# A change to a kernel

A Trainium2 kernel in raw Bass. Each change is traced through the code before it is run; then its result is given, and at the end why.

## The inputs

From the reference program:

~~~python
kernel_name = 'mk_audio_tower_d2_tok_audfeat768_r4_2b9d48'
~~~

The reference program's inputs, by name, type and shape:

~~~text
x: float32 [64, 256, 192]
L0_tok_w: float32 [192, 192]
L0_attn_time_decay: float32 [192]
L0_attn_time_first: float32 [192]
L0_attn_time_mix_k: float32 [1, 1, 192]
L0_attn_time_mix_v: float32 [1, 1, 192]
L0_attn_time_mix_r: float32 [1, 1, 192]
L0_attn_Wk: float32 [192, 192]
L0_attn_Wv: float32 [192, 192]
L0_attn_Wr: float32 [192, 192]
L0_attn_Wo: float32 [192, 192]
L0_ffn_in_weight: float32 [768, 192]
L0_ffn_in_bias: float32 [768]
L0_ffn_out_weight: float32 [768, 192]
L1_attn_Wq: float32 [192, 192]
L1_attn_Wk: float32 [192, 192]
L1_attn_bk: float32 [192]
L1_attn_Wv: float32 [192, 192]
L1_attn_bv: float32 [192]
L1_attn_gq: float32 [192]
L1_attn_gk: float32 [192]
L1_attn_Wo: float32 [192, 192]
L1_attn_bo: float32 [192]
L1_ffn_router_w: float32 [8, 192]
L1_ffn_w1: float32 [8, 192, 768]
L1_ffn_b1: float32 [8, 768]
L1_ffn_w2: float32 [8, 768, 192]
L1_ffn_b2: float32 [8, 192]
~~~

## The kernel

This version passes the check below. Parts that the changes do not touch are left out, as marked.

~~~python
from contextlib import ExitStack
import concourse.bass as bass
from concourse import mybir
ALU = mybir.AluOpType
ACT = mybir.ActivationFunctionType
AX = mybir.AxisListType
F32 = mybir.dt.float32
F32R = mybir.dt.float32r
BF16 = mybir.dt.bfloat16
U32 = mybir.dt.uint32
I32 = mybir.dt.int32
P = 128
EPS = 1e-5
STATE_FLOOR = -1e38
Z_CAP = 60.0
class Chain:
    def __init__(self, engine, sem, per_round):
        self.engine, self.sem, self.per_round = engine, sem, per_round
    def begin(self, r, n=0):
        self.base, self.n = r * self.per_round, n
    def link(self, ins, alone=None):
        self.n += 1
        ins.then_inc(self.sem, 1)
        self.engine.wait_ge(self.sem, self.base + self.n)
        if alone:
            alone(self.engine)
    def end(self):
        assert self.n == self.per_round, (self.n, self.per_round)
def build_tower(nc, a, out):
    NB, T2, C = a["x"].shape
    T = T2 // 2
    F = a["L0_ffn_upT"].shape[1]
    E = a["L1_ffn_routerT"].shape[1]
    HEADS, HD = 12, C // 12
    KC, CL = 2, C - P
    G = 4
    NG = NB // G
    N = G * T
    SEG, M = G + G // 2, N + N // 2
    SIDES = ((slice(0, G), slice(0, N)), (slice(G, SEG), slice(N, M)))
    FM = F // P
    HJ, HC = 4, HEADS // 4
    ET = 512
    ES = ET // P
    REGION = NB * T + ET
    NF, EH = NB * T * 2 // ET, ET // 2
    NT = NF + E - 1
    MAXT = NB * T // ET
    EARLY = 4
    NFU, NU = NF - EARLY, NT - EARLY
    HB, LB = 2, 4
    CH = 128
    INFO = 8
    ROW = INFO + C + CL
    assert T == P and N == 512 and 2 * CL == P and NT > 2 * LB and EARLY == LB
    seen = N * (NG - 1)
    assert 2 * seen >= E * 3 * ET and seen >= (E - 1) * ET
    rows_in = nc.dram_tensor("expert_rows_in", (E * REGION + ET, ROW), F32).ap()
    total = out.rearrange("b p c -> (b p) c")
    b1_columns = nc.dram_tensor("b1_columns", (E * P, FM), F32).ap()
    with ExitStack() as ctx:
        def sb(name, shape, dt=F32):
            return ctx.enter_context(nc.sbuf_tensor(name, shape, dt))
        ps = ctx.enter_context(nc.psum_tensor("ps", [P, 8, 512], F32))
# ... lines 65 to 71 left out
        def sg(name, shape, dt=F32):
            return towers.enter_context(nc.sbuf_tensor(name, shape, dt))
# ... lines 74 to 99 left out
        def flat(n):
            return buf[n][:, :]
        def steps(n):
            return buf[n][:, :].rearrange("p (s t) -> p s t", t=T)
# ... lines 104 to 128 left out
        before = sg("before", [P, P], BF16)
# ... lines 130 to 188 left out
        most = sg("most", [P, 2])
        most_off = sg("most_off", [1, EARLY])
        taken = sg("taken", [P, 2, E])
        n_seen = sg("n_seen", [P, E])
# ... lines 193 to 227 left out
        def ring(depth, name, shape, dt=F32):
            return [sb(f"{name}{b}", shape, dt) for b in range(depth)]
# ... lines 230 to 235 left out
        x_lo = ring(HB, "x_lo", [P, ET], F32R)
        eb1 = ring(LB, "eb1", [P, FM])
        eb2 = ring(LB, "eb2", [P, C])
        etoken = ring(LB, "etoken", [P, ES], U32)
        eweight = ring(LB, "eweight", [P, ES])
        first_is = ring(LB, "first_is", [P, ES])
        ex = ring(LB, "ex", [P, ES, ROW])
        h_full = sb("h_full", [P, FM, ET])
        h_hi, h_lo = [], []
# ... lines 245 to 266 left out
        S = {n: ctx.enter_context(nc.semaphore(n)) for n in names}
        e_w1 = [ctx.enter_context(nc.semaphore(f"e_w1_{b}")) for b in range(HB)]
        e_w2 = [ctx.enter_context(nc.semaphore(f"e_w2_{b}")) for b in range(HB)]
        e_bias = [ctx.enter_context(nc.semaphore(f"e_bias{b}")) for b in range(LB)]
        N_LOADS, SP_LOADS = 42, 33
        RESULT_LINKS = 2
        W1_LOADS, BIAS_LOADS = 3, 2
        e_rows_in = [ctx.enter_context(nc.semaphore(f"e_rows_in{b}")) for b in range(LB)]
        block = ctx.enter_context(nc.Block())
        def stand_alone(engine):
            engine.sem_inc(S["passed"], 1)
        def filling(g):
            return isinstance(g, int) and g < 3
        def fill_round(i):
            return isinstance(i, int) and 0 <= i < 3
        def after_fill(i):
            return isinstance(i, int) and i == 3
        def wkv_banks(g):
            if not filling(g):
                return dict(r=0, k=0, v=0)
            return dict(r=4, k=0, v=6) if g < 2 else dict(r=6, k=0, v=0)
        def queries_bank(t):
            return ps[:, 7 if t == 0 else 3, 0:HC * P]
        def stages(i):
            if isinstance(i, int):
                return [i - n if 0 <= i - n < NG else None for n in range(-1, 5)]
            return [i - n for n in range(-1, 5)]
        def rounds(engine, round_):
            for i in range(-1, 5):
                round_(i)
            with engine.Fori(5, NG - 1) as i:
                round_(i)
            for i in range(NG - 1, NG + 4):
                round_(i)
        def expert_steps(engine, step, first):
            for j in range(first, LB):
                step((j // LB, j % LB))
            whole = (NF - 2) // LB
            with engine.Fori(1, whole) as i:
                for u in range(LB):
                    step((i, u))
            for j in range(whole * LB, NT + 1):
                step((j // LB, j % LB))
        def shift(t, d):
            i, u = t
            i, u = i + (u + d) // LB, (u + d) % LB
            if isinstance(i, int) and not 0 <= LB * i + u < NT:
                return None
            return (i, u)
        def number(t):
            return LB * t[0] + t[1]
        def uses(t):
            kept = 1 if t[1] % HB == 0 and at_least(t, HB) else 0
            return (LB // HB) * t[0] + t[1] // HB + 1 - kept
        def splits(t, d=0):
            n = number(t) + d
            return n if not isinstance(t[0], int) or n >= HB else n + 1
        def at_least(t, n):
            return not isinstance(t[0], int) or number(t) >= n
        def last_round(i):
            return isinstance(i, int) and i == NG + 2
        def early(j):
            return (j // LB, j % LB)
        def rows_bank(t):
            return 2 if at_least(t, 1) else 0
        def subtiles(t):
            return ES if not isinstance(t[0], int) or number(t) < NF else ES // 2
        def rows_of(t):
            return subtiles(t) * P
        def added(t, d):
            j = number(t) + d + 1
            if not isinstance(t[0], int):
                return 16 * ES * j
            return 16 * (ES * min(j, NF) + ES // 2 * max(j - NF, 0))
        def chunked(w, ap):
            return [(w[:, 0], ap[0:P]), (w[:, 1], ap[CL:C])]
        def paired(w, ap):
            return [(w[:, 0], ap[0:P]), (w[0:CL, 1], ap[P:C]), (w[CL:P, 1], ap[P:C])]
        def compact(bank):
            return ps[:, bank:bank + 2, :].rearrange("p b n -> p (b n)")[:, 2 * N - M:2 * N]
        def row(ap):
            return ap.rearrange("(o n) -> o n", o=1)
        @block.sync
        def _(sp):
            x_view = a["x"].rearrange("b (t two) c -> t b (two c)", two=2)
            sp.dma_start(xt[:, :, :], x_view[:, 0:G, :]).then_inc(S["x_loaded"], 16)
            for dst, src in chunked(w_tok, a["L0_tok_w"]):
                sp.dma_start(dst, src).then_inc(S["tok_in"], 16)
            loads = [
                *paired(w_r, a["L0_attn_WrT"]),
                *paired(w_k, a["L0_attn_WkT"]),
                *paired(w_v, a["L0_attn_WvT"]),
                *paired(w_o, a["L0_attn_WoT"]),
            ]
            for dst, src in loads:
                sp.dma_start(dst, src).then_inc(S["weights_in"], 16)
            half = C // 2
            loads += [
                (chan[0:half, :, 0], a["L0_chan"][:, :, 0]),
                (chan[half:P, :, 0], a["L0_chan"][0:P - half, :, 1]),
                (chan[0:CL, :, 1], a["L0_chan"][P - half:half, :, 1]),
                (chan[CL:P, :, 1], a["L0_chan"][P - half:half, :, 1]),
            ]
            for dst, src in loads[-4:]:
                sp.dma_start(dst, src, allow_slow_non_contiguous=True).then_inc(S["weights_in"], 16)
            later = [
                *chunked(w_qkv[:, :, 0, 0:C], a["L1_attn_WqT"]),
                *chunked(w_qkv[:, :, 1, 0:C], a["L1_attn_WkT"]),
                *chunked(w_qkv[:, :, :, C:C + C // 2],
                         a["L1_attn_WvT"].rearrange("p (two c) -> p two c", two=2)),
            ]
            bv = row(a["L1_attn_bv"]).to_broadcast([P, C])
            later += [(b_raw[:, 0:C // 2], bv[:, 0:C // 2]),
                      (b_raw[:, C // 2:C // 2 + C], row(a["L1_attn_bk"]).to_broadcast([P, C])),
                      (b_raw[:, C // 2 + C:2 * C], bv[:, C // 2:C])]
            for dst, src in later:
                sp.dma_start(dst, src).then_inc(S["weights_in"], 16)
            gaps = []
            for n, name in enumerate(("L1_attn_gq", "L1_attn_gk")):
                heads_in = a[name].rearrange("(c j d) -> j d c", j=HJ, d=HD)
                gaps += [(gam[32 * j:32 * j + HD, n, :], heads_in[j]) for j in range(HJ)]
            sp.wait_ge(S["gaps_zeroed"], 1)
            for dst, src in gaps:
                sp.dma_start(dst, src, allow_slow_non_contiguous=True).then_inc(S["weights_in"], 16)
            sp.dma_start(b1_rows, a["L1_ffn_b1"].rearrange("e (m p) -> (e m) p", p=P)).then_inc(S["b1_in"], 16)
            assert len(loads) + len(later) + len(gaps) == SP_LOADS, (len(loads), len(later), len(gaps))
            def load_x(g):
                sp.wait_ge(S["a_stats"], g)
                sp.dma_start(xt[:, :, :], x_view[:, bass.ds(g * G, G), :]).then_inc(S["x_loaded"], 16)
            total_view = total.rearrange("(b p) c -> p b c", p=T)
            def store_h(g):
                sp.wait_ge(S["hF_ready"], G * (g + 1))
                sp.dma_start(total_view[:, bass.ds(g * G, G), :], resC[:, :, :]).then_inc(S["h_stored"], 16)
            def keep_h(g):
                sp.wait_ge(S["a_stats"], g + 1)
                if not isinstance(g, int) or g > 0:
                    sp.wait_ge(S["hB_ready"], g)
                sp.dma_start(hA_kept[:, :, :], hA[:, :, :]).then_inc(S["h_kept"], 16)
            load_x(1)
            keep_h(0)
            load_x(2)
            keep_h(1)
            load_x(3)
            keep_h(2)
            with sp.Fori(3, NG - 1) as i:
                load_x(i + 1)
                keep_h(i)
                store_h(i - 3)
            keep_h(NG - 1)
            store_h(NG - 4)
            store_h(NG - 3)
            store_h(NG - 2)
            sp.wait_ge(S["pad_tile_ready"], 1)
            sp.dma_start(rows_in[E * REGION:E * REGION + ET, :].rearrange("(p s) c -> p s c", s=ES),
                         pad_tile).then_inc(S["pads_stored"], 16)
            def load_rows(t):
                j, u = number(t), t[1]
                if at_least(t, LB):
                    sp.wait_ge(S["e_picked"], j - LB + 1)
                    sp.wait_ge(S["e_xT_psum"], j - LB + 1)
                at = sp.value_load(tile_row[0:1, bass.ds(j, 1)], min_val=0, max_val=E * REGION)
                sp.dma_start(ex[u][:, 0:subtiles(t), :],
                             rows_in[bass.ds(at, rows_of(t)), :].rearrange("(p s) c -> p s c", s=subtiles(t)))\
                    .then_inc(e_rows_in[u], 16)
            def expert(t):
                return sp.value_load(tile_exp[0:1, bass.ds(number(t), 1)], min_val=0, max_val=E - 1)
            def biases_of(t, e):
                u = t[1]
                if at_least(t, LB):
                    sp.wait_ge(S["e_y"], number(t) - LB + 1)
                sp.dma_start(eb1[u][:, :], b1_columns[bass.ds(e * P, P), :]).then_inc(e_bias[u], 16)
                sp.dma_start(eb2[u][:, :], a["L1_ffn_b2"][bass.ds(e, 1), :].to_broadcast([P, C]))\
                    .then_inc(e_bias[u], 16)
            def load_biases(t):
                biases_of(t, expert(t))
            def load_weights(t):
                j, b = number(t), t[1] % HB
                e = expert(t)
                w1 = a["L1_ffn_w1"]
                if at_least(t, HB):
                    sp.wait_ge(S["w_low"], splits(t, -HB))
                sp.dma_start(w1_raw[b][:, 0, :], w1[bass.ds(e * C, CH), :]).then_inc(e_w1[b], 16)
                for half in range(2):
                    sp.dma_start(w1_raw[b][half * CL:(half + 1) * CL, 1, :],
                                 w1[bass.ds(e * C + CH, CL), :]).then_inc(e_w1[b], 16)
                biases_of(t, e)
                if at_least(t, HB):
                    sp.wait_ge(S["w2_split"], splits(t, -HB))
                sp.dma_start(w2_raw[b][:, :, :],
                             a["L1_ffn_w2"][bass.ds(e * F, F), :].rearrange("(m p) n -> p m n", p=P))\
                    .then_inc(e_w2[b], 16)
            def e_step(t):
                if shift(t, 0):
                    load_rows(t)
                    load_weights(t)
            sp.wait_ge(S["first_ready"], 1)
            sp.wait_ge(S["b1_stored"], 16)
            load_weights(early(0))
            sp.wait_ge(S["scattered"], 16 * 2 * G * (NG - 1))
            load_rows(early(0))
            load_rows(early(1))
            load_weights(early(1))
            load_rows(early(2))
            load_rows(early(3))
            load_biases(early(2))
            store_h(NG - 1)
            load_weights(early(3))
            sp.wait_ge(S["pads_ready"], 1)
            for e in range(E):
                at = sp.value_load(pad_row[0:1, e:e + 1], min_val=e * REGION, max_val=(e + 1) * REGION - ET)
                sp.dma_start(rows_in[bass.ds(at, ET), :].rearrange("(p s) c -> p s c", s=ES),
                             pad_tile).then_inc(S["pads_stored"], 16)
            sp.wait_ge(S["pads_stored"], 16 * (E + 1))
            sp.wait_ge(S["scattered"], 16 * 2 * G * NG)
            sp.wait_ge(S["table_ready"], 1)
            expert_steps(sp, e_step, EARLY)
            sp.wait_ge(S["e_added"], added((0, NT - 1), 0))
        @block.tensor
        def _(pe):
            def transposes(src, bank):
                for t in range(G):
                    for k in range(KC):
                        last = nc.tensor.transpose(ps[:, bank + k, t * T:(t + 1) * T],
                                                   src[:, t, k * CL:k * CL + P], ident[:, :])
                return last
            def rest(n):
                return slice(CL * (1 - n), CL * (1 - n) + CL)
            def tokens_out(bank, xT, w):
                tiles = [(n, t) for t in range(2) for n in range(2)]
                def o(n, t):
                    return ps[:, bank + n, t * C:(t + 1) * C]
                def x(n, t, k):
                    at = k * N + (2 * n + t) * T
                    return xT[:, at:at + T]
                for n, t in tiles:
                    nc.tensor.matmul(o(n, t), x(n, t, n), w[:, n, :], start=(t == 0), stop=False)
                for n, t in tiles:
                    last = nc.tensor.matmul(o(n, t), x(n, t, 1 - n)[rest(n)], w[rest(n), 1 - n, :],
                                            start=False, stop=(t == 1))
                return last
            def transposes_paired(src, bank):
                out = compact(bank)
                for s in range(SEG):
                    last = nc.tensor.transpose(out[:, s * T:(s + 1) * T], src[:, s * T:(s + 1) * T], ident[:, :])
                return last
            def side(n):
                return slice(CL * n, CL * n + CL)
            def channels_out(bank, w, w_diag, rhs):
                out, half = compact(bank), N // 2
                for n in range(2):
                    nc.tensor.matmul(out[:, n * half:(n + 1) * half], w[:, 0, 0:P], rhs[:, n * half:(n + 1) * half],
                                     start=True, stop=False)
                for n in range(2):
                    nc.tensor.matmul(out[side(n), N:M], w[:, 0, P:C], rhs[:, n * half:(n + 1) * half],
                                     start=False, stop=False)
                for n in range(2):
                    nc.tensor.matmul(out[:, n * half:(n + 1) * half], w[side(n), 1, 0:P], rhs[side(n), N:M],
                                     start=False, stop=(n == 0))
                return nc.tensor.matmul(out[:, N:M], w_diag[:, :], rhs[:, N:M], start=False, stop=True)
            def tokens_paired(bank, xT, w):
                tiles = [(n, t) for t in range(2) for n in range(2)]
                def o(n, t):
                    return ps[:, bank + n, t * C:(t + 1) * C]
                for n, t in tiles:
                    at = (2 * n + t) * T
                    nc.tensor.matmul(o(n, t), xT[:, at:at + T], w[:, 0, :], start=(t == 0), stop=False)
                for n, t in tiles:
                    at = N + t * T
                    last = nc.tensor.matmul(o(n, t), xT[side(n), at:at + T], w[side(n), 1, :],
                                            start=False, stop=(t == 1))
                return last
            def a_delta(g):
                pe.wait_ge(S["x_diffed"], g + 1)
                if isinstance(g, int) and g == 0:
                    pe.wait_ge(S["ident_ready"], 1)
                if isinstance(g, int) and 0 < g < 3:
                    pe.wait_ge(S["k_ready"], g)
                elif not isinstance(g, int) or g > 0:
                    pe.wait_ge(S["v_ready"], g)
                transposes(xt, 0).then_inc(S["dT_psum"], 1)
            def a_scores(g):
                pe.wait_ge(S["dT_ready"], g + 1)
                if isinstance(g, int) and g == 0:
                    pe.wait_ge(S["tok_in"], 16 * KC)
                tokens_out(0, dT, w_tok).then_inc(S["tok_psum"], 1)
            def expert_biases():
                pe.wait_ge(S["b1_in"], 16)
                nc.tensor.transpose(ps[0:P, 7, 0:E * FM], b1_rows,
                                    ident[0:E * FM, 0:E * FM]).then_inc(S["b1_psum"], 1)
            def a_hidden(g):
                if isinstance(g, int) and g == 0:
                    expert_biases()
                pe.wait_ge(S["a_hn"], g + 1)
                if not isinstance(g, int) or g > 0:
                    pe.wait_ge(S["hB_ready"], g)
                transposes_paired(hnA, 0).then_inc(S["a_hT_psum"], 1)
            def a_r(g):
                pe.wait_ge(S["xr_ready"], g + 1)
                channels_out(wkv_banks(g)["r"], w_r, w_r_diag, xr).then_inc(S["r_psum"], 1)
            def a_k(g):
                if isinstance(g, int) and g == 0:
                    pe.wait_ge(S["weights_in"], 16 * N_LOADS)
                    pe.wait_ge(S["pool_consts"], 1)
                    pe.wait_ge(S["dve_consts"], 1)
                    pe.wait_ge(S["b1_ready"], 1)
                pe.wait_ge(S["xk_ready"], g + 1)
                if not filling(g):
                    pe.wait_ge(S["tanh_r_ready"], g + 1)
                channels_out(wkv_banks(g)["k"], w_k, w_k_diag, xk).then_inc(S["k_psum"], 1)
            def a_v(g):
                pe.wait_ge(S["xv_ready"], g + 1)
                pe.wait_ge(S["k_ready"], g + 1)
                channels_out(wkv_banks(g)["v"], w_v, w_v_diag, xv).then_inc(S["v_psum"], 1)
            def a_project(g, ga):
                pe.wait_ge(S["sy_ready"], g + 1)
                if ga is not None:
                    pe.wait_ge(S["tanh_ready"], ga + 1)
                tokens_paired(0, sy, w_o).then_inc(S["oproj_psum"], 1)
            def b_transposes(g):
                pe.wait_ge(S["b_hn"], g + 1)
                if not isinstance(g, int) or g > 1:
                    pe.wait_ge(S["hF_ready"], G * (g - 1))
                transposes(hnB, 2).then_inc(S["b_hT_psum"], 1)
            def c_transposes(g):
                pe.wait_ge(S["c_hn"], g + 1)
                if not isinstance(g, int) or g > 0:
                    pe.wait_ge(S["exp_ready"], 2 * G * g - 1)
                transposes(hnC, 4).then_inc(S["c_hT_psum"], 1)
            def r_transposes(g, gc):
                pe.wait_ge(S["r_hn"], g + 1)
                if gc is not None:
                    pe.wait_ge(S["qkv_out"], G * gc + G)
                transposes(hnR, 4).then_inc(S["r_hT_psum"], 1)
            def b_mlp_up(g, m):
                if isinstance(g, int) and g == 0 and m == 0:
                    pe.wait_ge(S["up_split"], 1)
                pe.wait_ge(S["b_low"], g + 1)
                if m >= 2:
                    pe.wait_ge(S["hid_ready"], FM * g + m - 1)
                terms = ((up_hi, hTB), (up_hi, hTB_lo), (up_lo, hTB))
                for n, (w, x) in enumerate(terms):
                    nc.tensor.matmul(ps[:, 2 + m % 2, :], w[:, m % 2, m * P:(m + 1) * P], x[:, m % 2, :],
                                     start=(n == 0), stop=False)
                if m % 2:
                    for n, (w, x) in enumerate(terms):
                        for k in range(2):
                            q = m - 1 + k
                            last = nc.tensor.matmul(ps[:, 2 + k, :], w[rest(k), 1 - k, q * P:(q + 1) * P],
                                                    x[rest(k), 1 - k, :], start=False, stop=(n == 2))
                    last.then_inc(S["up_psum"], 2)
            def b_mlp_down(g, ts):
                pe.wait_ge(S["hid_ready"], FM * g + FM)
                for t in ts:
                    for m in range(FM):
                        last = nc.tensor.matmul(ps[:, 2 + t // 2, (t % 2) * C:(t % 2 + 1) * C],
                                                hid[:, m, t * T:(t + 1) * T], w_down[:, m, :],
                                                start=(m == 0), stop=(m == FM - 1))
                if t == G - 1:
                    last.then_inc(S["down_psum"], 1)
# ... lines 626 to 628 left out
                def o(t, n):
                    return ps[:, 4 + 2 * (t % 2) + n, 0:half]
# ... lines 631 to 647 left out
            def heads_transposed(bank, src, t):
                for c in range(HC):
                    last = nc.tensor.transpose(ps[:, bank, c * P:(c + 1) * P],
                                               src[:, t, HJ * c:HJ * c + HJ, :].rearrange("p h d -> p (h d)"),
                                               ident[:, :])
                return last
            def counts(groups):
                pe.wait_ge(S["base_ready"], groups)
                nc.tensor.matmul(ps[:, 7, 0:E], ones_bf[:, :], run_bf[:, :],
                                 start=True, stop=True).then_inc(S["counts_psum"], 1)
            def c_keys(g, gr):
                if gr is not None:
                    pe.wait_ge(S["slots_ready"], gr + 1)
                pe.wait_ge(S["k_norm"], g + 1)
                if isinstance(gr, int) and gr == NG - 2:
                    counts(gr + 1)
                    pe.wait_ge(S["seen"], 1)
                for t in range(G):
                    heads_transposed(4 + t, kpad, t).then_inc(S["kT_psum"], 1)
            def c_queries(g, t, gb=None):
                if t == 0:
                    pe.wait_ge(S["q_norm"], g + 1)
                    pe.wait_ge(S["kT_ready"], G * g + G)
                else:
                    pe.wait_ge(S["qT_ready"], G * g + t)
                    if gb is not None:
                        pe.wait_ge(S["hC_ready"], gb + 1)
                heads_transposed(7 if t == 0 else 3, qpad, t).then_inc(S["qT_psum"], 1)
# ... lines 676 to 703 left out
            def c_project(g, t):
                pe.wait_ge(S["oT_ready"], G * g + t + 1)
                if t == 0:
                    pe.wait_ge(S["qT_ready"], G * g + G)
                else:
                    pe.wait_ge(S["hF_ready"], G * g + t)
                for c, rows in enumerate((P, C - P + 1)):
                    last = nc.tensor.matmul(ps[:, 3, 0:C], oT[0:rows, t % 2, c, :], w_ao[0:rows, c, :],
                                            start=(c == 0), stop=(c == 1))
                last.then_inc(S["aproj_psum"], 1)
            def r_logits(g):
                pe.wait_ge(S["r_hT"], g + 1)
                for k, rows in enumerate((slice(0, P), rest(0))):
                    for t in range(G):
                        last = nc.tensor.matmul(ps[:, 6, t * E:(t + 1) * E], hTC[rows, k, t * T:(t + 1) * T],
                                                w_router[rows, k, :], start=(k == 0 and t == 0),
                                                stop=(k == KC - 1 and t == G - 1))
                last.then_inc(S["logits_psum"], 1)
# ... lines 722 to 725 left out
                def all_of(ap, n):
                    return ap.rearrange("p (o e) -> p o e", o=1).to_broadcast([P, n, E])
# ... lines 728 to 734 left out
            def e_transposes(t):
                j, u = number(t), t[1]
                pe.wait_ge(e_rows_in[u], (t[0] + 1) * 16)
                if at_least(t, 1):
                    pe.wait_ge(S["x_low"], j)
                    pe.wait_ge(S["e_hid"], FM * (j - 1) + 4)
                for s in range(subtiles(t)):
                    for k in range(2):
                        last = nc.tensor.transpose(ps[:, rows_bank(t) + k, s * P:(s + 1) * P],
                                                   ex[u][:, s, INFO + k * CH:INFO + (k + 1) * CH], ident[:, :])
                last.then_inc(S["e_xT_psum"], 1)
            def e_up(t):
                j, b, n_rows = number(t), t[1] % HB, rows_of(t)
                pe.wait_ge(S["x_low"], j + 1)
                pe.wait_ge(S["w_high"], splits(t))
                pe.wait_ge(S["w_low"], splits(t))
                if at_least(t, 1):
                    pe.wait_ge(S["e_hid"], FM * j)
                for m in range(FM):
                    if m >= 4:
                        pe.wait_ge(S["e_hid"], FM * j + m - 3)
                    if m == 3 and not at_least(t, 1):
                        pe.wait_ge(S["hF_ready"], G * NG)
                    f = slice(m * P, (m + 1) * P)
# ... lines 759 to 764 left out
            def e_down(t):
                j, b = number(t), t[1] % HB
                pe.wait_ge(S["e_hid"], FM * j + FM)
                pe.wait_ge(S["e_hid_low"], FM * j + FM)
                pe.wait_ge(S["w2_split"], splits(t))
                if at_least(t, 1):
                    pe.wait_ge(S["d_exp"], RESULT_LINKS * j)
                else:
# ... lines 773 to 873 left out
            def e_step(t):
                if shift(t, 1):
                    e_up(shift(t, 1))
                if shift(t, 2):
                    e_transposes(shift(t, 2))
                if shift(t, 0):
                    e_down(t)
            expert_steps(pe, e_step, 1)
        @block.scalar
        def _(act):
            def two(bank, rows, cols):
                return ps[0:rows, bank:bank + 2, 0:cols]
            def normalise(dst, src, scale, bias, ts):
                for n, t in enumerate(ts):
                    last = nc.scalar.activation(dst(n), src(n), ACT.Identity, bias=bias[:, t:t + 1],
                                                scale=scale[:, t:t + 1])
                return last
            def ln_out(g, name, dst, src, scale, bias):
                act.wait_ge(S[f"{name}_rstd"], g + 1)
                normalise(lambda t: dst[:, t, :], lambda t: src[:, t, :], scale, bias,
                          range(G)).then_inc(S[f"{name}_hn"], 1)
            def a_out(g):
                act.wait_ge(S["a_rstd"], g + 1)
                normalise(lambda t: hnA[:, t * T:(t + 1) * T], lambda t: hA[:, t, 0:P], rstdA, shiftA, range(G))
                normalise(lambda t: hnA[:, N + t % 2 * T + t // 2 * CL:N + t % 2 * T + (t // 2 + 1) * CL],
                          lambda t: hA[:, t, P:C], rstdA, shiftA, range(G)).then_inc(S["a_hn"], 1)
            def r_out(g):
                if not isinstance(g, int) or g > 0:
                    act.wait_ge(S["scattered"], 16 * 2 * G * g)
                ln_out(g, "r", hnR, resC, rstdR, shiftR)
            def c_residual(g):
                act.wait_ge(S["c_rstd"], g + 1)
                if not isinstance(g, int) or g > 0:
                    act.wait_ge(S["r_hn"], g)
                    act.wait_ge(S["h_stored"], 16 * g)
                normalise(lambda t: resC[:, t, :], lambda t: hC[:, t, :], twiceC, shiftC,
                          range(G)).then_inc(S["res_ready"], 1)
            def heads(ap):
                return ap.rearrange("p (h d) -> p h d", d=HD)
            def c_k_norm(g):
                act.wait_ge(S["qk_rstd"], g + 1)
                normalise(lambda t: kpad[:, t, :, 0:HD], lambda t: heads(qk[:, t, 1, :]), rstd_qk, shift_qk,
                          range(1, 2 * G, 2)).then_inc(S["k_norm"], 1)
            def c_q_norm(g):
                act.wait_ge(S["qk_rstd"], g + 1)
                normalise(lambda t: qpad[:, t, :, 0:HD], lambda t: heads(qk[:, t, 0, :]), rstd_qk, shift_qk,
                          range(0, 2 * G, 2)).then_inc(S["q_norm"], 1)
            def a_delta(g):
                act.wait_ge(S["dT_psum"], g + 1)
                nc.scalar.activation(dT.rearrange("p (k n) -> p k n", k=KC), two(0, P, N),
                                     ACT.Copy).then_inc(S["dT_ready"], 1)
            def a_scores(g):
                act.wait_ge(S["tok_psum"], g + 1)
                nc.scalar.activation(tanh_d.rearrange("p (h t) c -> p h (t c)", h=2), two(0, P, 2 * C),
                                     ACT.Tanh, scale=0.5).then_inc(S["tanh_ready"], 1)
            def expert_biases():
                act.wait_ge(S["b1_psum"], 1)
                nc.scalar.activation(b1_cols, ps[0:P, 7, 0:E * FM], ACT.Copy).then_inc(S["b1_ready"], 1)
                act.wait_ge(S["b1_ready"], 1)
                act.dma_start(b1_columns.rearrange("(e p) m -> p e m", p=P),
                              b1_cols.rearrange("p (e m) -> p e m", m=FM)).then_inc(S["b1_stored"], 16)
            def a_hidden(g):
                act.wait_ge(S["a_hT_psum"], g + 1)
                nc.scalar.activation(hTA[:, :, 1:T + 1], compact(0).rearrange("p (s t) -> p s t", t=T),
                                     ACT.Copy).then_inc(S["a_hT"], 1)
            def a_gate(g):
                act.wait_ge(S["r_psum"], g + 1)
                nc.scalar.activation(tanh_r[:, :], compact(wkv_banks(g)["r"]), ACT.Tanh, scale=0.5).then_inc(S["tanh_r_ready"], 1)
            def a_kv(g, name, dst):
                if isinstance(g, int) and g == 0 and name == "k":
                    expert_biases()
                    act.wait_ge(S["weights_in"], 16 * N_LOADS)
                    act.wait_ge(S["dve_consts"], 1)
                act.wait_ge(S[f"{name}_psum"], g + 1)
                nc.scalar.activation(dst[:, :], compact(wkv_banks(g)[name]), ACT.Copy).then_inc(S[f"{name}_ready"], 1)
            def a_keep_exp(g):
                act.wait_ge(S["keep_arg"], g + 1)
                nc.scalar.activation(keep[:, :, 1:T], keep[:, :, 1:T], ACT.Exp).then_inc(S["keep_ready"], 1)
            def a_take_exp(g):
                act.wait_ge(S["take_arg"], g + 1)
                nc.scalar.activation(take, take, ACT.Exp).then_inc(S["take_ready"], 1)
            def a_z_exp(g):
                act.wait_ge(S["z_ready"], g + 1)
                nc.scalar.activation(z_s, z_s, ACT.Exp).then_inc(S["zexp_ready"], 1)
            def transposed(g, name, dst, bank):
                act.wait_ge(S[f"{name}_hT_psum"], g + 1)
                nc.scalar.activation(dst[:, :, :], two(bank, P, N), ACT.Copy).then_inc(S[f"{name}_hT"], 1)
            def b_gelu(g, m):
                if isinstance(g, int) and g == 0 and m == 0:
                    act.wait_ge(S["b1_stored"], 16)
                act.wait_ge(S["up_psum"], FM * g + m + 1)
                nc.scalar.activation(hid[:, m, :], ps[:, 2 + m % 2, :], ACT.Gelu,
                                     bias=b_up[:, m:m + 1]).then_inc(S["hid_ready"], 1)
            def c_qkv(g, t):
                act.wait_ge(S["qkv_psum"], G * g + t + 1)
                if not isinstance(g, int) or g > 0:
                    act.wait_ge(S["vpad_ready"], G * (g - 1) + t + 1)
                bank = 4 + 2 * (t % 2)
                nc.scalar.activation(qk[:, t, :, :], two(bank, P, C), ACT.Copy)
                nc.scalar.activation(v_s[:, t, :].rearrange("p (two c) -> p two c", two=2),
                                     ps[:, bank:bank + 2, C:C + C // 2], ACT.Copy).then_inc(S["qkv_out"], 1)
            def c_queries(g, t):
                act.wait_ge(S["qT_psum"], G * g + t + 1)
                nc.scalar.activation(qT[:, t % 2, :], queries_bank(t), ACT.Copy).then_inc(S["qT_ready"], 1)
            def c_exps(g, t, half):
                act.wait_ge(S["max_ready"], 2 * (G * g + t) + half + 1)
                for j in (2 * half, 2 * half + 1):
                    for c in range(HC):
                        last = nc.scalar.activation(probs[:, t % 2, HJ * c + j, :], ps[:, 4 + j, c * P:(c + 1) * P],
                                                    ACT.Exp, bias=nmax[:, t, j, c:c + 1],
                                                    accum_out=psums[:, t, HJ * c + j:HJ * c + j + 1])
                last.then_inc(S["exp_ready"], 1)
            def c_values(g, t):
                act.wait_ge(S["oT_psum"], G * g + t + 1)
                nc.scalar.activation(oT[:, t % 2, 0, :], ps[:, 2, 0:P], ACT.Copy)
                nc.scalar.activation(oT[0:C - P, t % 2, 1, :], ps[0:C - P, 2, P:2 * P],
                                     ACT.Copy).then_inc(S["oT_ready"], 1)
            def r_twice(g):
                act.wait_ge(S["r_hn"], g + 1)
                nc.scalar.activation(hnR_twice, hnR[:, :, CH:C], ACT.Copy).then_inc(S["r_twice"], 1)
            def r_gap(g):
                act.wait_ge(S["gap_ready"], g + 1)
                if not isinstance(g, int) or g > 0:
                    act.wait_ge(S["scattered"], 16 * 2 * G * g)
                nc.scalar.activation(rowR[:, :, 0], gap[:, :], ACT.Tanh, scale=-0.5).then_inc(S["egap_ready"], 1)
            def e_weights(t):
                b = t[1] % HB
                act.wait_ge(e_w1[b], uses(t) * 16 * W1_LOADS)
                if at_least(t, HB):
                    act.wait_ge(S["e_up_psum"], FM * (number(t) - HB + 1))
                nc.scalar.activation(w1_hi[b][:, :, :], w1_raw[b][:, :, :], ACT.Copy).then_inc(S["w_high"], 1)
            def e_rows(t):
                b = t[1] % HB
                act.wait_ge(S["e_xT_psum"], number(t) + 1)
                if at_least(t, HB):
                    act.wait_ge(S["e_up_psum"], FM * (number(t) - HB + 1))
                nc.scalar.activation(x_hl[b][:, :, 0:rows_of(t)], ps[:, rows_bank(t):rows_bank(t) + 2, 0:rows_of(t)],
                                     ACT.Copy).then_inc(S["x_high"], 1)
            def e_gelu(t, ms=range(FM)):
                j, u, b, n = number(t), t[1], t[1] % HB, rows_of(t)
                for m in ms:
                    act.wait_ge(S["e_up_psum"], FM * j + m + 1)
                    if m == 0:
                        act.wait_ge(e_bias[u], (t[0] + 1) * 16 * BIAS_LOADS)
                        if at_least(t, HB):
                            act.wait_ge(S["e_down_psum"], j - HB + 1)
                    if at_least(t, 1):
                        act.wait_ge(S["e_hid_low"], FM * (j - 1) + m + 1)
                    nc.scalar.activation(h_full[:, m, 0:n], ps[:, m % 4, 0:n], ACT.Gelu, bias=eb1[u][:, m:m + 1])
# ... lines 1023 to 1130 left out
            def e_step(t):
                if shift(t, 2):
                    e_weights(shift(t, 2))
                if shift(t, 1):
                    e_gelu(shift(t, 1))
                if shift(t, 2):
                    e_rows(shift(t, 2))
            expert_steps(act, e_step, 3)
        @block.gpsimd
        def _(pool):
# ... lines 1141 to 1188 left out
            def r_tokens(g):
                tokens.begin(g)
                if isinstance(g, int) and g == 0:
                    pool.wait_ge(S["weights_in"], 16 * N_LOADS)
                    pool.wait_ge(S["dve_consts"], 1)
                if not isinstance(g, int) or g > 0:
                    pool.wait_ge(S["scattered"], 16 * 2 * G * g)
                    stand_alone(pool)
                tokens.link(nc.gpsimd.tensor_copy(rowR[:, :, 4], token_f[:, :]), stand_alone)
                tokens.link(nc.gpsimd.tensor_scalar(token_f[:, :], token_f[:, :], float(N), None, ALU.add))
                tokens.end()
# ... lines 1200 to 1210 left out
            def e_weights(t):
                b = t[1] % HB
                pool.wait_ge(S["w_high"], splits(t))
                if at_least(t, HB):
                    pool.wait_ge(S["e_up_psum"], FM * (number(t) - HB + 1))
                nc.gpsimd.tensor_tensor(w1_lo[b][:, :, :], w1_raw[b][:, :, :], w1_hi[b][:, :, :].bitcast(F32),
                                        ALU.subtract).then_inc(S["w_low"], 1)
            def e_add(t):
                j, u, b = number(t), t[1], t[1] % HB
                pool.wait_ge(S["e_y"], j + 1)
                if at_least(t, 1):
                    pool.wait_ge(S["e_added"], added(t, -1))
                stand_alone(pool)
# ... lines 1224 to 1228 left out
            def scattered_late(g):
                return not isinstance(g, int) or 0 <= g < NG - 2
# ... lines 1231 to 1244 left out
            def e_step(t):
                if shift(t, 2):
                    e_weights(shift(t, 2))
                if shift(t, -1):
                    e_add(shift(t, -1))
            pool.wait_ge(S["h_stored"], 16 * NG)
            expert_steps(pool, e_step, 1)
        @block.vector
        def _(dve):
# ... lines 1254 to 1305 left out
            def statistics(chain, src, st, mv, n):
                for t in range(n):
                    last = nc.vector.bn_stats(st[:, t, :], src(t))
                chain.link(last, stand_alone)
                for t in range(n):
                    last = nc.vector.bn_aggr(mv[:, t, :], st[:, t, :])
                return last
            def a_delta(g):
                dve.wait_ge(S["x_loaded"], 16 * (g + 1))
                nc.vector.tensor_tensor(delta, xt[:, :, 0:C], xt[:, :, C:2 * C],
                                        ALU.subtract).then_inc(S["x_diffed"], 1)
                if isinstance(g, int) and g == 0:
                    zeros()
            def a_tokens(g):
                dve.wait_ge(S["tanh_ready"], g + 1)
                if not isinstance(g, int) or g > 0:
                    dve.wait_ge(S["h_kept"], 16 * g)
                tok.begin(g)
                tok.link(nc.vector.scalar_tensor_tensor(tanh_d, tanh_d, 1.0, delta, ALU.add, ALU.mult))
                tok.link(nc.vector.scalar_tensor_tensor(hA[:, :, :], tanh_d, 0.5, xt[:, :, C:2 * C],
                                                        ALU.mult, ALU.add))
                statistics(tok, lambda t: hA[:, t, :], statsA, mvA, G).then_inc(S["a_stats"], 1)
# ... lines 1328 to 1356 left out
            def a_fraction_args(g):
                wkv.begin(g, 1)
                for k, (_, cols) in enumerate(SIDES):
                    last = nc.vector.scalar_tensor_tensor(z_s[:, cols], k_s[:, cols], chan[:, 1, k:k + 1],
                                                          o_s[:, cols], ALU.add, ALU.subtract)
                wkv.link(last)
                z_steps = steps(0)
                nc.vector.tensor_scalar(z_steps[:, :, 1:T], z_steps[:, :, 1:T], Z_CAP, None, ALU.min)
                nc.vector.memset(z_steps[:, :, 0:1], Z_CAP).then_inc(S["z_ready"], 1)
            def a_scan_p(g):
                wkv.begin(g, 2)
                dve.wait_ge(S["take_ready"], g + 1)
                dve.wait_ge(S["v_ready"], g + 1)
                wkv.link(nc.vector.tensor_tensor(take_v, take, v_c[:, :], ALU.mult))
                dve.wait_ge(S["keep_ready"], g + 1)
                nc.vector.tensor_tensor_scan(p_s[:, 1:M + 1], keep_flat, take_v, 0.0, ALU.mult, ALU.add)
            def a_scan_q(g):
                wkv.begin(g, 3)
                wkv.link(nc.vector.tensor_tensor_scan(q_s[:, 1:M + 1], keep_flat, take, 0.0, ALU.mult, ALU.add))
            def a_denominator(g):
                wkv.begin(g, 4)
                dve.wait_ge(S["zexp_ready"], g + 1)
                wkv.link(nc.vector.tensor_tensor(keep_flat, z_s, q_s[:, 0:M], ALU.add))
            def a_numerator(g):
                wkv.begin(g, 6)
                wkv.link(nc.vector.tensor_tensor(take_v, z_s, v_c[:, :], ALU.mult))
                wkv.link(nc.vector.tensor_tensor(take_v, take_v, p_s[:, 0:M], ALU.add))
            def a_reciprocal(g, n):
                q = M // 4
                last = nc.vector.reciprocal(keep_flat[:, n * q:(n + 1) * q], keep_flat[:, n * q:(n + 1) * q])
                if n == 3:
                    wkv.begin(g, 5)
                    wkv.link(last)
            def a_gate(g):
                dve.wait_ge(S["tanh_r_ready"], g + 1)
                wkv.begin(g, 8)
                wkv.link(nc.vector.scalar_tensor_tensor(take, tanh_r[:, :], 1.0, take_v, ALU.add, ALU.mult))
                wkv.end()
                nc.vector.tensor_tensor(sy[:, :], take, keep_flat, ALU.mult).then_inc(S["sy_ready"], 1)
            def a_residual(g):
                dve.wait_ge(S["oproj_psum"], g + 1)
                dve.wait_ge(S["h_kept"], 16 * (g + 1))
                nc.vector.scalar_tensor_tensor(
                    hB[:, :, :].rearrange("p (h t) c -> p h (t c)", h=2), ps[:, 0:2, 0:2 * C], 0.5,
                    hA_kept[:, :, :].rearrange("p (h t) c -> p h (t c)", h=2), ALU.mult,
                    ALU.add).then_inc(S["hB_ready"], 1)
            def ln_stats(g, name, src, st, mv):
                chain = lns[name]
                chain.begin(g)
                statistics(chain, lambda t: src[:, t, :], st, mv, G).then_inc(S[f"{name}_stats"], 1)
                chain.end()
            def b_mlp_add(g, gc):
                dve.wait_ge(S["down_psum"], g + 1)
                if gc is not None:
                    dve.wait_ge(S["res_ready"], gc + 1)
                nc.vector.tensor_tensor(hC[:, :, :].rearrange("p (h t) c -> p h (t c)", h=2), ps[:, 2:4, 0:2 * C],
                                        hB[:, :, :].rearrange("p (h t) c -> p h (t c)", h=2),
                                        ALU.add).then_inc(S["hC_ready"], 1)
                dve.wait_ge(S["hC_ready"], g + 1)
                ln_stats(g, "c", hC, statsC, mvC)
            def b_stats(g):
                dve.wait_ge(S["hB_ready"], g + 1)
                ln_stats(g, "b", hB, statsB, mvB)
            def c_qk_stats(g):
                dve.wait_ge(S["qkv_out"], G * g + G)
                qkc.begin(g)
                statistics(qkc, lambda n: qk[:, n // 2, n % 2, :], stats_qk, mv_qk, 2 * G).then_inc(S["qk_stats"], 1)
                qkc.end()
            def up_halves():
                dve.wait_ge(S["weights_in"], 16 * N_LOADS)
                nc.vector.tensor_copy(up_hi[:, :, :], up_raw).then_inc(S["up_high"], 1)
                dve.wait_ge(S["up_high"], 1)
                nc.vector.tensor_tensor(up_lo[:, :, :], up_raw, up_hi[:, :, :].bitcast(F32),
                                        ALU.subtract).then_inc(S["up_split"], 1)
            def b_low(g):
                dve.wait_ge(S["b_hT"], g + 1)
                nc.vector.tensor_tensor(hTB_lo[:, :, :], ps[:, 2:4, :], hTB[:, :, :].bitcast(F32),
                                        ALU.subtract).then_inc(S["b_low"], 1)
            def c_keys(g, t):
                dve.wait_ge(S["kT_psum"], G * g + t + 1)
                nc.vector.tensor_tensor(kT[:, t, :].rearrange("p (c k) -> p c k", k=P),
                                        ps[:, 4 + t, 0:HC * P].rearrange("p (c k) -> p c k", k=P),
                                        gamma[:, :].rearrange("p (c o) -> p c o", o=1).to_broadcast([P, HC, P]),
                                        ALU.mult).then_inc(S["kT_ready"], 1)
            def c_max(g, t, half):
                dve.wait_ge(S["scores_psum"], 2 * (G * g + t) + half + 1)
                nc.vector.tensor_reduce(nmax[:, t, 2 * half:2 * half + 2, :],
                                        ps[:, 4 + 2 * half:6 + 2 * half, 0:HC * P]
                                        .rearrange("p j (c q) -> p j c q", q=P),
                                        AX.X, ALU.max, negate=True).then_inc(S["max_ready"], 1)
# ... lines 1447 to 1476 left out
            def pad_fill():
                table.begin(0)
                link = table.link
                dve.wait_ge(S["a_stats"], NG)
                link(nc.vector.memset(pad_tile, 0.0))
                nc.vector.tensor_copy(pad_tile[:, :, 4], pad_token[:, :]).then_inc(S["pad_tile_ready"], 1)
            def count_seen():
                dve.wait_ge(S["counts_psum"], 1)
                nc.vector.tensor_copy(n_seen[:, :], ps[:, 7, 0:E]).then_inc(S["seen"], 1)
                dve.wait_ge(S["seen"], 1)
            def first_tiles():
# ... lines 1488 to 1502 left out
                nc.vector.memset(place_in[:, :], 0.0)
                nc.vector.tensor_copy(tile_exp[:, 0:EARLY], expert_of[0:1, 0:EARLY])
                nc.vector.scalar_tensor_tensor(tile_row[:, 0:EARLY], expert_of[0:1, 0:EARLY], float(REGION), most_off[:, :],
                                               ALU.mult, ALU.add).then_inc(S["first_ready"], 1)
                nc.vector.tensor_copy(mth[:, :, :], mth_i[:, :, :])
# ... lines 1508 to 1557 left out
            def e_weights(t):
                b = t[1] % HB
                w2_chain.begin(splits(t) - 1)
                dve.wait_ge(e_w2[b], uses(t) * 16)
                if at_least(t, HB):
                    dve.wait_ge(S["e_down_psum"], number(t) - HB + 1)
                w2_chain.link(nc.vector.tensor_copy(w2_hl[b][:, :, 0:C], w2_raw[b][:, :, :]))
                w2_chain.end()
                nc.vector.tensor_tensor(w2_hl[b][:, :, C:2 * C], w2_raw[b][:, :, :], w2_hl[b][:, :, 0:C].bitcast(F32),
                                        ALU.subtract).then_inc(S["w2_split"], 1)
            def e_low(t, ms=range(FM)):
                j, b, n = number(t), t[1] % HB, rows_of(t)
                for m in ms:
                    dve.wait_ge(S["e_hid"], FM * j + m + 1)
                    nc.vector.tensor_tensor(h_lo[b][:, m, 0:n], h_full[:, m, 0:n], h_hi[b][:, m, 0:n].bitcast(F32),
                                            ALU.subtract).then_inc(S["e_hid_low"], 1)
            def e_rows(t):
                b, n = t[1] % HB, rows_of(t)
                dve.wait_ge(S["x_high"], number(t) + 1)
                nc.vector.tensor_tensor(x_lo[b][:, 0:n], ps[:, rows_bank(t), 0:n], x_hl[b][:, 0, 0:n].bitcast(F32), ALU.subtract)
                nc.vector.tensor_tensor(x_hl[b][CL:P, 1, 0:n], ps[CL:P, rows_bank(t) + 1, 0:n], x_hl[b][CL:P, 1, 0:n].bitcast(F32),
                                        ALU.subtract).then_inc(S["x_low"], 1)
            def e_pick(t):
                j, u, n = number(t), t[1], subtiles(t)
                pick_chain.begin(j)
                dve.wait_ge(e_rows_in[u], (t[0] + 1) * 16)
                if at_least(t, LB):
                    dve.wait_ge(S["e_added"], added(t, -LB))
                pick_chain.link(nc.vector.tensor_tensor(first_is[u][:, 0:n], ex[u][:, 0:n, 2],
                                                       expert_of[:, bass.ds(j, 1)].to_broadcast([P, n]),
# ... lines 1588 to 1594 left out
            def e_result(t):
                u, b, n = t[1], t[1] % HB, subtiles(t)
                exp_chain.begin(number(t))
                dve.wait_ge(S["e_down_psum"], number(t) + 1)
                dve.wait_ge(e_bias[u], (t[0] + 1) * 16 * BIAS_LOADS)
                if at_least(t, HB):
                    dve.wait_ge(S["e_added"], added(t, -HB))
                dve.wait_ge(S["e_picked"], number(t) + 1)
                exp_chain.link(nc.vector.tensor_tensor(
                    ey[b][:, 0:n, :], ps[:, 4:4 + n, 0:C],
# ... lines 1605 to 1632 left out
            def round_(i):
# ... lines 1634 to 1641 left out
                if isinstance(gs, int) and gs == NG - 1:
                    e_low(early(0), (4, 5))
                    e_weights(early(1))
                    for j in range(EARLY):
                        e_pick(early(j))
                if gb is not None: a_reciprocal(gb, 3)
# ... lines 1648 to 1697 left out
            def per(ap, n, shape):
                return ap.rearrange("p (o e) -> p o e" if n else "p (e o) -> p e o", o=1).to_broadcast(shape)
# ... lines 1700 to 1741 left out
            for n, tiles in ((0, 3.0), (1, 1.0)):
                nc.vector.tensor_scalar(begun[:, n, :], exp_f[:, :], most[:, n:n + 1], tiles * ET, ALU.is_equal, ALU.mult)
            nc.vector.tensor_scalar(expert_of[:, EARLY:NT], exp_f[:, :], float(E - 1), None, ALU.min)
            link(nc.vector.scalar_tensor_tensor(off_f[:, :], exp_f[:, :], float(REGION), off_f[:, :],
                                                ALU.mult, ALU.add))
            nc.vector.tensor_copy(tile_exp[:, EARLY:NT], expert_of[0:1, EARLY:NT])
            link(nc.vector.tensor_tensor(off_f[:, :], off_f[:, :], base_f[:, :], ALU.add))
            for n in range(2):
                link(nc.vector.tensor_tensor(off_f[:, :], off_f[:, :], begun[:, n, :], ALU.add))
            link(nc.vector.tensor_copy(tile_row[:, EARLY:NT], off_f[0:1, :]))
            dve.sem_inc(S["table_ready"], 1)
            table.end()
            e_result(early(1))
            def e_step(t):
                if shift(t, 1):
                    e_low(shift(t, 1))
                if shift(t, 2):
                    e_rows(shift(t, 2))
                if shift(t, 1):
                    e_weights(shift(t, 1))
                if shift(t, 0):
                    if at_least(t, EARLY):
                        e_pick(t)
                    e_result(t)
            expert_steps(dve, e_step, 2)
def kernel(**inputs):
# ... lines 1768 to 1773 left out
    def chunks(v):
        return v.reshape(2, -1).T
# ... lines 1776 to 1797 left out
    for name, v in laid.items():
        v = _np.ascontiguousarray(v)
        arrays[f"in_{name}"] = v
        args[name] = nc.dram_tensor(f"in_{name}", v.shape, _mybir.dt.from_np(v.dtype), kind="ExternalInput").ap()
    B, T2, C = w["x"].shape
    out = nc.dram_tensor("out_0", (B, T2 // 2, C), _mybir.dt.float32, kind="ExternalOutput").ap()
# ... lines 1804 to 1806 left out
~~~

## The check

Each version is built for the chip and then run in the instruction-level simulator with its race detector on. The run must end, and the outputs must be finite and agree with the reference within bounds. A version can fail by a data race, a semaphore race, a deadlock, NaN or inf, wrong values, a read of memory that it has not written, or a refusal by the build. The simulator fills memory that was never written with NaN and refuses most reads of bytes that still belong to an earlier tile.

## Change 1, to the kernel above

~~~diff
--- before.py
+++ after.py
@@ -439,7 +439,7 @@
                     .then_inc(e_bias[u], 16)
             def load_biases(t):
                 biases_of(t, expert(t))
-            def load_weights(t):
+            def load_up(t):
                 j, b = number(t), t[1] % HB
                 e = expert(t)
                 w1 = a["L1_ffn_w1"]
@@ -450,15 +450,23 @@
                     sp.dma_start(w1_raw[b][half * CL:(half + 1) * CL, 1, :],
                                  w1[bass.ds(e * C + CH, CL), :]).then_inc(e_w1[b], 16)
                 biases_of(t, e)
+            def load_down(t):
+                b = t[1] % HB
+                e = expert(t)
                 if at_least(t, HB):
                     sp.wait_ge(S["w2_split"], splits(t, -HB))
                 sp.dma_start(w2_raw[b][:, :, :],
                              a["L1_ffn_w2"][bass.ds(e * F, F), :].rearrange("(m p) n -> p m n", p=P))\
                     .then_inc(e_w2[b], 16)
+            def load_weights(t):
+                load_up(t)
+                load_down(t)
             def e_step(t):
                 if shift(t, 0):
                     load_rows(t)
-                    load_weights(t)
+                    load_up(t)
+                if shift(t, -1) and at_least(shift(t, -1), EARLY):
+                    load_down(shift(t, -1))
             sp.wait_ge(S["first_ready"], 1)
             sp.wait_ge(S["b1_stored"], 16)
             load_weights(early(0))
~~~

### Trace

1. Hunks in order.
 - `load_weights` is renamed `load_up`: w1 into `w1_raw[b]`, the `w_low` wait, `e_w1[b]`, then `biases_of`.
 - New `load_down(t)`: loads `expert(t)` itself, waits `w2_split >= splits(t, -HB)`, writes `w2_raw[b]`, adds 16 to `e_w2[b]`.
 - A new `load_weights` calls both, for the early tiles.
 - `e_step(t)` now does `load_rows(t)`, `load_up(t)`, then `load_down(shift(t, -1))` under `at_least(shift(t, -1), EARLY)`.

2. `load_up` and its early use. `e` is still defined where w1 and `biases_of(t, e)` use it. `load_weights(early(0))`, `(1)` and `(3)` issue the same DMAs in the same order; the only extra is a second `value_load` of `tile_exp[0, j]`, written before `first_ready`. Tile 2 gets only `load_biases(early(2))`, which `splits` and `uses` account for. This part is equivalent.

3. Can the delay deadlock? The w2 load of tile j now sits behind `load_rows(j+1)` and `load_up(j+1)`. Take j=5: those need `e_picked >= 3`, `e_xT_psum >= 3`, `w_low >= splits(6,-2)=4` and `e_y >= 3`. Vector needs w2 of tile 5 in step 4, after `e_result` of tile 3; `e_y` 3 is tile 2's result, earlier. `w_low` 4 is tile 4's split, done by Pool in step 2 after act's step 2. No cycle appears from the printed waits; the bodies of `e_result`, `e_pick` and `e_up` are partly left out.

4. The tail. `expert_steps` runs j up to NT inclusive. At j=NT `shift(t, 0)` is None, while `shift(t, -1)` gives NT-1, so the last w2 load is issued. At the join with the loop, step `whole*LB` loads down tile `whole*LB-1`, which the last loop trip (u=3) left for it. The tail closes.

5. The loop's first trip. `expert_steps(sp, e_step, EARLY)` has `range(4, 4)` empty, so the first step is in `engine.Fori(1, whole)`, i=1, u=0. There `shift((i,0), -1)` is `(i + (-1)//4, 3)` = `(i-1, 3)`. Does the guard exclude tile 3? `at_least` is `not isinstance(t[0], int) or number(t) >= n`: with a loop register it is True at trace time for every trip. So at i=1 the body runs `load_down` for tile 4*0+3 = 3, although `load_weights(early(3))` already loaded it.

6. What does the duplicate wait for? `splits((i-1,3), -2)` has a register index, so it returns n = 3-2 = 1, giving `w2_split >= 1`. The static early call computed n=1, below HB, hence 2. The value 1 was passed long ago. The duplicate DMA therefore writes `w2_raw[1]` at once.

7. Does another wait on SP order it behind the first load of tile 3 or its reader? Before it, in order: `pads_ready`, `pads_stored`, `scattered`, `table_ready`, then `e_picked >= 1`, `e_xT_psum >= 1`, `w_low >= 2`, `e_y >= 1`. Nothing waits on `e_w2[1]`. The printed wait on `e_w2[1]` for that DMA is in Vector's `e_weights` for tile 3, waiting `e_w2[1] >= uses*16` = (0+1+1)*16 = 32. It runs in Vector's step j=2 (`expert_steps(dve, e_step, 2)`, `shift(t, 1)`), after `table_ready` and `e_result(early(1))`. `e_y >= 1` needs only tile 0. So Vector's two reads of `w2_raw[1]` (`tensor_copy` and subtract) are not ordered before the second write. That is a write against read on the same bytes.

8. Semaphore effect. `e_w2[1]` gains 16 extra. Loads 1, 3 and the duplicate can reach 48. Tile 5 waits uses=(2*1+0+1)*16 = 48 and can pass before its own w2 arrives, so it splits stale weights or races with that load. Every later odd tile is off by one load.

9. Middle trips: i=2, u=0 gives tile 7, due and loaded once; u=1..3 give tiles 4i..4i+2, once each. Slot 0 counts stay right. Only the i=1 trip duplicates.

10. Ranking. The duplicate write to `w2_raw[1]` occurs on every schedule and is unordered with Vector's reads. The forecast is a data race on `w2_raw[1]`; a semaphore race on `e_w2[1]` is the nearest alternative, and wrong values come later.

Verdict before the run: it fails with a data race (chance of passing: 3 in 100).

### Result

The version failed with a data race.

~~~text
RaceCondition: Single-core race (core 0)
READ(w2_raw1) without proper synchronization with prior op WRITE(w2_raw1) that updates e_w2_1 to 48, but this READ only waited on e_w2_1 >= 32. The prior op is SDMA packets on HWDGE queue of SP (qSPDynamicHW) engines 0,1,2,3,4,5,6,7,8,9,10,11,12,13,14,15 (#123 on engine 0).
Prior Instruction I-596 :  SP DMACopy out=[dt.float32@w2_raw1_set:[[1152, 128], [192, 6], [1, 192]], R64[SP_bcreg0_lo:SP_bcreg0_hi]] in=[dt.float32@in_L1_ffn_w2_set:R[SP_tmp_594][[192, 128], [24576, 6], [1, 192]], R64[SP_bcreg0_lo:SP_bcreg0_hi]] queue=qSPDynamicHW mode=Copy oob_is_err=True cce_op=AluOpType.bypass single_packet=False ant_dge_precooked=True  update:S[e_w2_1]+=16
Current Instruction I-10988 : DVE TensorCopy wait:S[e_down_psum]>=2 out=[dt.float32r@w2_hl1_set:[[2304, 128], [384, 6], [1, 192]]] in=[dt.float32@w2_raw1_set:[[1152, 128], [1, 1152]]]  update:S[d_w2]++1
~~~

## Trying a fix

Steps 5, 7 and 8 found it. The third increment of `e_w2_1`, to 48, is I-596, the repeated tile 3 load from the `i=1`, `u=0` trip. I-10988 is Vector's tile 3 copy: `e_down_psum>=2` is 3-2+1, and its counted wait is 32.

~~~diff
--- before.py
+++ after.py
@@ -299,9 +299,9 @@
             for i in range(NG - 1, NG + 4):
                 round_(i)
-        def expert_steps(engine, step, first):
-            for j in range(first, LB):
+        def expert_steps(engine, step, first, trip=1):
+            for j in range(first, trip * LB):
                 step((j // LB, j % LB))
             whole = (NF - 2) // LB
-            with engine.Fori(1, whole) as i:
+            with engine.Fori(trip, whole) as i:
                 for u in range(LB):
                     step((i, u))
@@ -488,5 +488,5 @@
             sp.wait_ge(S["scattered"], 16 * 2 * G * NG)
             sp.wait_ge(S["table_ready"], 1)
-            expert_steps(sp, e_step, EARLY)
+            expert_steps(sp, e_step, EARLY, 2)
             sp.wait_ge(S["e_added"], added((0, NT - 1), 0))
         @block.tensor
~~~

SP now writes out steps 4 to 7 with plain numbers, so the guard rejects tile 3 at step 4 and each later w2 load is issued once; the loop starts at `i=2` with tile 7. Waits for tiles 4 to 6 keep their counts, and the other engines keep their default trip. The loop bound must exceed 2, which the round structure implies. The remaining risks are a cycle through left-out bodies and the extra unrolled code; both look small. Chance of passing: 90 in 100.

The patched version passed the check.

The pass confirms that the repeated tile 3 load was the fault, and shows no deadlock from the delayed w2 loads; the patched version was not run on a chip. It cures the fault, adds no wait and keeps the whole deferral, giving up only one rolled trip on SP. Leaving tile 3's w2 out of the early code would be another place.

## Why change 1 failed

The rule comes from the code: `at_least` returns True for any register index, so the EARLY guard cannot exclude a tile that a backward shift reaches on the first dynamic trip. Before the change `load_weights(t)` took only the current tile, at least 4 in the loop.

A chip would be harmed (not run): the duplicate rewrites tile 3's own bytes, but tile 5's wait can be met before its load lands. The Trainium skill's DMA page states that only the full increment proves that data landed.

The trace in hindsight. The forecast was right. Step 5 decided it, with steps 6 and 7 supplying the passed wait and the unordered reader. One detail of step 3 is wrong: `expert_steps(act, e_step, 3)` starts at step 3, so there is no step 2 on act, and the `w_high` of tile 4 must come from lines left out; the forecast does not rest on it. Step 7 leaves unsaid that the duplicate carries the same bytes, so the lasting damage is the extra 16 in step 8. That miscount is absent from the patched version, which loads tile 3 once. The failing run stopped at the race and did not settle step 3's absence of a deadlock; the patched version keeps the same delay, and its pass supports that in the simulator. It also keeps the tail and the join of step 4 and the later trips of step 9, starting at `i=2`, so its pass supports those too.

To carry over. When a loop step is changed to act on the previous tile, evaluate the shifted index on the first dynamic trip, and check whether guards such as `at_least` test a register index or simply return True. A tile loaded twice also shifts every later count on its semaphore.
